# A change to a kernel

A Trainium2 kernel in raw Bass. Each change is traced through the code before it is run; then its result is given, and at the end why.

## The inputs

From the reference program:

~~~python
kernel_name = 'mk_conv_seq_d2_conv_nchw32_r4_3a845d'
~~~

The reference program's inputs, by name, type and shape:

~~~text
x: float32 [16, 32, 32, 32]
L0_conv_g_weight: float32 [512, 512]
L1_conv_mask: float32 [8, 1, 64, 64]
L1_conv_dw_weight: float32 [32, 1, 3, 3]
L1_conv_pw_weight: float32 [32, 32, 1, 1]
~~~

## The kernel

This version passes the check below.

~~~python
import concourse.bass as bass
from concourse import mybir
from contextlib import ExitStack
def build(nc, x, g_weight, dw_weight, pw_weight, out):
    f32 = mybir.dt.float32
    ALU = mybir.AluOpType
    ACT = mybir.ActivationFunctionType
    N, C, H, W = x.shape
    QUADS = 4
    P = QUADS * C
    G = N // QUADS
    K = 8
    HP, WP = H // K, W // K
    BANK = 512
    PAD = 3
    CW = W + 2 * PAD
    AW = W + 2
    TAPS = 3
    SHIFTS = (1, 3)
    DIRS = ((1, 1), (1, 0), (1, -1), (0, 1))
    ND = len(DIRS)
    PLANES = [(s * dy, s * dx) for s in SHIFTS for dy, dx in DIRS]
    NP = len(PLANES)
    SLOT = (0, 1, 2, 0, 1, 1, 0, 2)
    SLOTS = 3
    T = HP + 1
    DIRECT = [0] * (T - 2) + [G // 2, 0]
    WARM_BEFORE_W, WARM_BEFORE_X = 2, 3
    DVE_PLANES = 3
    S_ROWS = [(max(0, K * t - PAD), min(H, K * (t + 1) - PAD)) for t in range(T)]
    V_ROWS = [(max(0, K * t - PAD - 1), min(H, K * (t + 1) - PAD - 1)) for t in range(T)]
    V_ROWS[T - 1] = (V_ROWS[T - 1][0], H)
    gw_v = g_weight.rearrange("(o w) i -> o (w i)", w=WP)
    x_v = x.rearrange("n c (h k) x -> (c h) n (k x)", h=HP)
    dw_v = dw_weight.rearrange("(r c) a i j -> r c (a i j)", r=1).to_broadcast([QUADS, C, TAPS * TAPS])
    pw_v = pw_weight.rearrange("o (r c) a b -> o r (c a b)", r=1).to_broadcast([C, QUADS, C])
    out_v = out.rearrange("(g q) c y x -> (q c) g (y x)", q=QUADS)
    with ExitStack() as ctx:
        def sb(name, shape):
            return ctx.enter_context(nc.sbuf_tensor(name, shape, f32))
        def sem(name):
            return ctx.enter_context(nc.semaphore(name))
        in_window = [QUADS * (G - DIRECT[t]) * (v1 - v0) * AW for t, (v0, v1) in enumerate(V_ROWS)]
        window_at = [0] * (T - 1) + [max(in_window)]
        stage_at = max(window_at[-1] + in_window[-1], N * K * W + WP * C * HP * WP)
        early = sb("early", [P, stage_at + 2 * G * K * W])
        x_sb = early[:, 0:N * K * W].rearrange("p (n f) -> p n f", n=N)
        w_at = N * K * W
        w_sb = early[:, w_at:w_at + WP * C * HP * WP].rearrange("p (m i k) -> p m k i", m=WP, k=WP)
        wt_at = w_at + WP * C * HP * WP
        wT = early[:, wt_at:wt_at + WP * WP * P].rearrange("p (k m o) -> p k m o", k=WP, m=WP)
        wT_h = early[:, wt_at:wt_at + WP * WP * P].rearrange("p (k m c h) -> p k m h c", k=WP, m=WP, h=HP)
        window = [early[:, at:at + n].rearrange("p (q g f) -> p q g f", q=QUADS, g=G - d)
                  for at, n, d in zip(window_at, in_window, DIRECT)]
        stage = [early[:, stage_at + i * G * K * W:stage_at + (i + 1) * G * K * W] for i in range(2)]
        cen = sb("cen", [P, G, H + 2 * PAD, CW])
        att = sb("att", [P, G, H + 2, AW])
        u = [sb(f"u{j}", [P, G, (H if dy else K) + dy, W + abs(dx)]) for j, (dy, dx) in enumerate(PLANES)]
        m1 = sb("m1", [P, G * K * W])
        m3 = sb("m3", [P, G * K * W])
        eye = sb("eye", [P, (2 * WP - 1) * P])
        pw_sb = sb("pw_sb", [C, QUADS, C])
        dw_sb = sb("dw_sb", [P, TAPS * TAPS])
        w_tap = sb("w_tap", [P, TAPS * TAPS, C])
        w_block = sb("w_block", [P, TAPS * TAPS, P])
        wc = sb("wc", [P, TAPS, C])
        slots = ctx.enter_context(nc.psum_tensor("slots", [P, SLOTS * 2 * BANK], f32))
        acc = ctx.enter_context(nc.psum_tensor("acc", [P, 2 * BANK], f32))
        w_loaded = sem("w_loaded")
        x_loaded = sem("x_loaded")
        taps_loaded = sem("taps_loaded")
        window_loaded = sem("window_loaded")
        window_loaded_pool = sem("window_loaded_pool")
        last_window_dve = sem("last_window_dve")
        last_window_act = sem("last_window_act")
        windows_padded = sem("windows_padded")
        wc_padded = sem("wc_padded")
        stored = [sem("stored_0"), sem("stored_1")]
        eye_zeroed = sem("eye_zeroed")
        eye_ready = sem("eye_ready")
        cen_padded = sem("cen_padded")
        att_padded = sem("att_padded")
        w_turned = sem("w_turned")
        wT_ready = sem("wT_ready")
        pw_turned = sem("pw_turned")
        w_tap_ready = sem("w_tap_ready")
        wc_ready = sem("wc_ready")
        w_block_zeroed = sem("w_block_zeroed")
        w_block_ready = sem("w_block_ready")
        mixed = sem("mixed")
        cen_ready = sem("cen_ready")
        u_ready = sem("u_ready")
        u_ready_dve = sem("u_ready_dve")
        u_copied = sem("u_copied")
        multiplied = sem("multiplied")
        compared = sem("compared")
        weighed = sem("weighed")
        att_ready = sem("att_ready")
        convolved = sem("convolved")
        sigmoid_ready = sem("sigmoid_ready")
        gate_ready = sem("gate_ready")
        gated_pool = sem("gated_pool")
        gated = sem("gated")
        def rows(t):
            return S_ROWS[t][1] - S_ROWS[t][0]
        def u_new(j, t):
            dy = PLANES[j][0]
            r0, r1 = S_ROWS[t]
            return (r0 + (dy if t else 0), r1 + dy)
        def u_rows(j, r0, r1, col, t):
            base = 0 if PLANES[j][0] else S_ROWS[t][0]
            return u[j][:, :, r0 - base:r1 - base, col:col + W]
        def subtract(eng, j, t):
            dy, dx = PLANES[j]
            r0, r1 = u_new(j, t)
            left, wide = PAD + min(0, dx), W + abs(dx)
            base = 0 if dy else S_ROWS[t][0]
            return eng.tensor_tensor(
                u[j][:, :, r0 - base:r1 - base, :],
                cen[:, :, PAD + r0:PAD + r1, left:left + wide],
                cen[:, :, PAD + r0 - dy:PAD + r1 - dy, left - dx:left - dx + wide], ALU.subtract)
        def here(j, t):
            return u_rows(j, *S_ROWS[t], max(0, -PLANES[j][1]), t)
        def ahead(j, t):
            dy, dx = PLANES[j]
            r0, r1 = S_ROWS[t]
            return u_rows(j, r0 + dy, r1 + dy, max(0, dx), t)
        def packed(ap, n_rows):
            return ap[:, 0:G * n_rows * W].rearrange("p (g y x) -> p g y x", g=G, x=W)
        def slot(j, t):
            return slots[:, SLOT[j] * 2 * BANK:SLOT[j] * 2 * BANK + G * rows(t) * W]
        def slot_px(j, t):
            return slot(j, t).rearrange("p (g y x) -> p g y x", g=G, x=W)
        def n_compared(j, t):
            return NP * t - 2 * t + (ND - 1) * (j // ND) + j % ND
        def wait_slot(eng, j, t):
            before = [i for i in range(j) if SLOT[i] == SLOT[j]]
            if not before and t == 0:
                eng.wait_ge(wc_ready, 1)
                return
            i, t = (before[-1], t) if before else (max(i for i in range(NP) if SLOT[i] == SLOT[j]), t - 1)
            if i == NP - 1:
                eng.wait_ge(att_ready, t + 1)
            elif i % ND == 0:
                eng.wait_ge(multiplied, NP * t + i + 1)
            else:
                eng.wait_ge(compared, n_compared(i, t))
        PARTS = QUADS * TAPS
        SP_PARTS = [PARTS] * (T - 2) + [7, 0]
        DVE_LAST, ACT_LAST = range(0, 7), range(7, PARTS)
        def conv(t):
            return slots if t == T - 1 else acc
        def result(eng, t):
            r0, r1 = V_ROWS[t]
            eng.wait_ge(gate_ready, t + 1)
            gate_px = packed(stage[t % 2], r1 - r0)
            return eng.tensor_tensor(gate_px, gate_px, cen[:, :, PAD + r0:PAD + r1, PAD:PAD + W], ALU.mult)
        def part(t, n):
            r0, r1 = V_ROWS[t]
            q, i = divmod(n, TAPS)
            return (window[t][C * i:C * (i + 1), q],
                    att[C * q:C * (q + 1), DIRECT[t]:G, r0 + i:r1 + i, :].rearrange("p g y x -> p g (y x)"))
        block = ctx.enter_context(nc.Block())
        @block.sync
        def _(sp):
            sp.dma_start(early[:, w_at:wt_at], gw_v).then_inc(w_loaded, 16)
            sp.dma_start(pw_sb[:], pw_v).then_inc(taps_loaded, 16)
            sp.dma_start(dw_sb[:], dw_v).then_inc(taps_loaded, 16)
            sp.dma_start(x_sb, x_v).then_inc(x_loaded, 16)
            def store(t):
                r0, r1 = V_ROWS[t]
                if t < T - 2:
                    sp.wait_ge(gated_pool, t + 1)
                else:
                    sp.wait_ge(gated, t - (T - 2) + 1)
                sp.dma_start(out_v[:, :, r0 * W:r1 * W],
                             stage[t % 2][:, 0:G * (r1 - r0) * W].rearrange("p (g f) -> p g f", g=G)
                             ).then_inc(stored[t % 2], 16)
            sp.wait_ge(att_padded, 1)
            sp.wait_ge(mixed, 2 * HP)
            n = window_at[-1] + in_window[-1]
            r = -(-n // ((WP - 1) * P))
            sp.dma_start(early[TAPS * C:P, 0:n].rearrange("p (r f) -> p r f", r=r),
                         eye[TAPS * C:P, 0:n // r].rearrange("p (r f) -> p r f", r=1).to_broadcast(
                             [P - TAPS * C, r, n // r])).then_inc(windows_padded, 16)
            for t in range(T):
                if 1 <= t < T - 1:
                    sp.wait_ge(convolved, t)
                sp.wait_ge(att_ready, t + 1)
                for n in range(SP_PARTS[t]):
                    sp.dma_start(*part(t, n)).then_inc(window_loaded, 16)
                if t >= 1:
                    store(t - 1)
            store(T - 1)
            sp.wait_ge(stored[0], 16 * ((T + 1) // 2))
            sp.wait_ge(stored[1], 16 * (T // 2))
        @block.gpsimd
        def _(pool):
            nc.gpsimd.memset(eye[:], 0.0).then_inc(eye_zeroed, 1)
            pool.wait_ge(eye_zeroed, 1)
            mid = eye[:, (WP - 1) * P:WP * P]
            nc.gpsimd.affine_select(out=mid, in_=mid, compare_op=ALU.not_equal, fill=1.0, base=0,
                                    pattern=[[-1, P]], channel_multiplier=1).then_inc(eye_ready, 1)
            nc.gpsimd.memset(w_block[:], 0.0).then_inc(w_block_zeroed, 1)
            for edge in (att[:, :, 0, :], att[:, :, H + 1, :], att[:, :, 1:H + 1, 0], att[:, :, 1:H + 1, W + 1]):
                last = nc.gpsimd.memset(edge, 0.0)
            last.then_inc(att_padded, 1)
            pool.wait_ge(cen_padded, 1)
            for t in range(T):
                pool.wait_ge(cen_ready, min(2 * HP, 2 * (t + 1)))
                for j in range(DVE_PLANES if t == 0 else 0, NP):
                    if PLANES[j][0] == 0 and t >= 1:
                        pool.wait_ge(multiplied, NP * (t - 1) + j + 1)
                    subtract(nc.gpsimd, j, t).then_inc(u_ready, 1)
                if 2 <= t < T - 1:
                    result(pool, t - 2).then_inc(gated_pool, 1)
            t = T - 2
            pool.wait_ge(att_ready, t + 1)
            pool.wait_ge(convolved, t)
            for n in range(SP_PARTS[t], PARTS):
                pool.dma_start(*part(t, n)).then_inc(window_loaded_pool, 16)
            result(pool, T - 3).then_inc(gated_pool, 1)
        @block.scalar
        def _(act):
            def move_mixed(half):
                h = half // 2
                if half == 0:
                    act.wait_ge(cen_padded, 1)
                act.wait_ge(mixed, half + 1)
                for w in (2 * (half % 2), 2 * (half % 2) + 1):
                    last = nc.scalar.activation(
                        cen[:, :, PAD + K * h:PAD + K * (h + 1), PAD + K * w:PAD + K * (w + 1)],
                        acc[:, w * G * K * K:(w + 1) * G * K * K].rearrange("p (g y x) -> p g y x", g=G, x=K),
                        ACT.Copy)
                last.then_inc(cen_ready, 1)
            def copy_ahead(j, t):
                if t == 0 and j < DVE_PLANES:
                    act.wait_ge(u_ready_dve, j + 1)
                else:
                    act.wait_ge(u_ready, NP * t + j + 1 - DVE_PLANES)
                wait_slot(act, j, t)
                nc.scalar.activation(slot_px(j, t), ahead(j, t), ACT.Copy).then_inc(u_copied, 1)
            def gate(t):
                n = G * (V_ROWS[t][1] - V_ROWS[t][0]) * W
                act.wait_ge(convolved, t + 1)
                nc.scalar.activation(conv(t)[:, 0:n], conv(t)[:, 0:n], ACT.Sigmoid).then_inc(sigmoid_ready, 1)
                act.wait_ge(sigmoid_ready, t + 1)
                if t >= 2:
                    act.wait_ge(stored[t % 2], 16 * (t // 2))
                nc.scalar.activation(stage[t % 2][:, 0:n], conv(t)[:, 0:n], ACT.Copy, bias=1.0).then_inc(gate_ready, 1)
            between = {(0, 1): 2, (0, 3): 3, (0, 6): 4, (1, 0): 5, (1, 2): 6, (1, 4): 7}
            move_mixed(0)
            move_mixed(1)
            for t in range(T):
                for j in range(NP):
                    copy_ahead(j, t)
                    if (t, j) in between:
                        move_mixed(between[t, j])
                    if j == ND - 1 and t >= 2:
                        gate(t - 2)
            act.wait_ge(att_ready, T)
            for n in ACT_LAST:
                last = nc.scalar.activation(*part(T - 1, n), ACT.Copy)
            last.then_inc(last_window_act, 1)
            gate(T - 2)
            gate(T - 1)
        @block.vector
        def _(dve):
            for edge in (cen[:, :, 0:PAD, :], cen[:, :, PAD + H:, :],
                         cen[:, :, PAD:PAD + H, 0:PAD], cen[:, :, PAD:PAD + H, PAD + W:]):
                last = nc.vector.memset(edge, 0.0)
            last.then_inc(cen_padded, 1)
            nc.vector.memset(wc[TAPS * C:P], 0.0).then_inc(wc_padded, 1)
            dve.wait_ge(eye_ready, 1)
            for k in range(WP):
                dve.wait_ge(w_turned, k + 1)
                nc.vector.tensor_tensor(
                    wT[:, k].rearrange("p m o -> p (m o)"), slots[:, k * BANK:(k + 1) * BANK],
                    eye[:, (WP - 1 - k) * P:(2 * WP - 1 - k) * P], ALU.add).then_inc(wT_ready, 1)
            dve.wait_ge(taps_loaded, 32)
            dve.wait_ge(pw_turned, 1)
            pwT = slots[:, 4 * BANK:4 * BANK + C]
            nc.vector.scalar_tensor_tensor(
                w_tap[:], pwT.rearrange("p (r c) -> p r c", r=1).to_broadcast([P, TAPS * TAPS, C]), -0.5,
                dw_sb[:].rearrange("p (k r) -> p k r", r=1).to_broadcast([P, TAPS * TAPS, C]),
                ALU.mult, ALU.mult).then_inc(w_tap_ready, 1)
            dve.wait_ge(w_tap_ready, 1)
            for i in range(TAPS):
                last = nc.vector.tensor_copy(wc[C * i:C * (i + 1)], w_tap[C * i:C * (i + 1), TAPS * i:TAPS * (i + 1)])
            last.then_inc(wc_ready, 1)
            dve.wait_ge(w_block_zeroed, 1)
            for q in range(QUADS):
                last = nc.vector.tensor_copy(w_block[C * q:C * (q + 1), :, C * q:C * (q + 1)], w_tap[C * q:C * (q + 1)])
            last.then_inc(w_block_ready, 1)
            def multiply(j, t):
                dve.wait_ge(u_copied, NP * t + j + 1)
                if j % ND == 0:
                    m = (m1, m3)[j // ND]
                    nc.vector.tensor_tensor(packed(m, rows(t)), slot_px(j, t), here(j, t),
                                            ALU.mult).then_inc(multiplied, 1)
                else:
                    nc.vector.tensor_tensor(slot_px(j, t), slot_px(j, t), here(j, t),
                                            ALU.mult).then_inc(multiplied, 1)
            def compare(j, t, done):
                n = G * rows(t) * W
                m = (m1, m3)[j // ND]
                dve.wait_ge(multiplied, done)
                if j % ND > 1:
                    dve.wait_ge(compared, n_compared(j, t) - 1)
                dst = slot(j, t) if j == NP - 1 else m[:, 0:n]
                nc.vector.tensor_tensor(dst, slot(j, t), m[:, 0:n], ALU.max).then_inc(compared, 1)
            dve.wait_ge(cen_ready, 2)
            for j in range(min(2, DVE_PLANES)):
                subtract(nc.vector, j, 0).then_inc(u_ready_dve, 1)
            for t in range(T):
                for what, j in (("m", 0), ("m", 1), ("m", 2), ("x", 1), ("m", 3), ("x", 2), ("m", 4), ("x", 3),
                                ("m", 5), ("m", 6), ("x", 5), ("m", 7), ("x", 6), ("x", 7)):
                    if what == "m":
                        if t == 0 and j + 2 < DVE_PLANES:
                            subtract(nc.vector, j + 2, 0).then_inc(u_ready_dve, 1)
                        multiply(j, t)
                    else:
                        compare(j, t, NP * t + j + 1)
                n = G * rows(t) * W
                dve.wait_ge(compared, n_compared(NP - 1, t))
                nc.vector.scalar_tensor_tensor(m3[:, 0:n], m1[:, 0:n], 3.0, slot(NP - 1, t), ALU.mult,
                                               ALU.add).then_inc(weighed, 1)
                nc.vector.scalar_tensor_tensor(slot(NP - 1, t), slot(NP - 1, t), 3.0, m1[:, 0:n], ALU.mult,
                                               ALU.add).then_inc(weighed, 1)
                r0, r1 = S_ROWS[t]
                dve.wait_ge(weighed, 2 * (t + 1))
                nc.vector.tensor_tensor(att[:, :, 1 + r0:1 + r1, 1:1 + W], slot_px(NP - 1, t),
                                        packed(m3, rows(t)), ALU.min).then_inc(att_ready, 1)
            for n in DVE_LAST:
                if n == DVE_LAST[0]:
                    dve.wait_ge(att_ready, T)
                last = nc.vector.tensor_copy(*part(T - 1, n))
            last.then_inc(last_window_dve, 1)
            for t in (T - 2, T - 1):
                result(dve, t).then_inc(gated, 1)
        @block.tensor
        def _(pe):
            pe.wait_ge(eye_ready, 1)
            def warm(n):
                for _ in range(n):
                    nc.tensor.matmul(acc[:, 0:BANK], eye[:, 0:P], eye[:, 0:BANK], start=True, stop=True)
            warm(WARM_BEFORE_W)
            pe.wait_ge(w_loaded, 16)
            ident = eye[:, (WP - 1) * P:WP * P]
            for k in range(WP):
                for m in range(WP):
                    at = (k * WP + m) * P
                    last = nc.tensor.transpose(slots[:, at:at + P], w_sb[:, m, k], ident)
                last.then_inc(w_turned, 1)
            pe.wait_ge(taps_loaded, 32)
            nc.tensor.transpose(slots[:, 4 * BANK:4 * BANK + C],
                                pw_sb[:].rearrange("p i c -> p (i c)"), ident[0:C, 0:C]).then_inc(pw_turned, 1)
            pe.wait_ge(wT_ready, WP)
            warm(WARM_BEFORE_X)
            pe.wait_ge(x_loaded, 16)
            x_q = early[:, 0:N * K * W].rearrange("p (g q k w j) -> p q w g k j", g=G, q=QUADS, k=K, w=WP)
            for h in range(HP):
                for w in range(WP):
                    half = 2 * h + w // 2
                    if w % 2 == 0 and half >= 2:
                        pe.wait_ge(cen_ready, half - 1)
                    for k in range(WP):
                        for q in range(QUADS):
                            last = nc.tensor.matmul(
                                acc[C * q:C * (q + 1), w * G * K * K:(w + 1) * G * K * K],
                                wT_h[:, k, w, h], x_q[:, q, k],
                                start=k == 0, stop=k == WP - 1)
                    if w % 2:
                        last.then_inc(mixed, 1)
            pe.wait_ge(wc_ready, 1)
            pe.wait_ge(wc_padded, 1)
            pe.wait_ge(windows_padded, 16)
            pe.wait_ge(cen_ready, 2 * HP)
            for t in range(T):
                r0, r1 = V_ROWS[t]
                n_img = BANK // ((r1 - r0) * W)
                if 1 <= t < T - 1:
                    pe.wait_ge(gate_ready, t)
                if DIRECT[t]:
                    pe.wait_ge(w_block_ready, 1)
                    pe.wait_ge(att_ready, t + 1)
                for b in range(DIRECT[t] // n_img):
                    for tap in range(TAPS * TAPS):
                        dy, dx = divmod(tap, TAPS)
                        nc.tensor.matmul(
                            conv(t)[:, b * BANK:(b + 1) * BANK], w_block[:, tap],
                            att[:, b * n_img:(b + 1) * n_img, r0 + dy:r1 + dy, dx:dx + W],
                            start=tap == 0, stop=tap == TAPS * TAPS - 1)
                pe.wait_ge(window_loaded, 16 * sum(SP_PARTS[:t + 1]))
                if t == T - 2:
                    pe.wait_ge(window_loaded_pool, 16 * (PARTS - SP_PARTS[t]))
                if t == T - 1:
                    pe.wait_ge(last_window_dve, 1)
                    pe.wait_ge(last_window_act, 1)
                for b in range(DIRECT[t] // n_img, G // n_img):
                    g0 = b * n_img - DIRECT[t]
                    for i in range(TAPS):
                        for q in range(QUADS):
                            src = window[t][:, q, g0:g0 + n_img].rearrange("p g (y x) -> p g y x", x=AW)
                            last = nc.tensor.matmul(
                                conv(t)[C * q:C * (q + 1), b * BANK:(b + 1) * BANK], wc[:, i, :],
                                src[:, :, :, i:i + W], start=i == 0, stop=i == TAPS - 1)
                last.then_inc(convolved, 1)
_INS = ['x', 'L0_conv_g_weight', 'L1_conv_dw_weight', 'L1_conv_pw_weight']
_OUTS = [((16, 32, 32, 32), 'float32')]
def kernel(**inputs):
    import numpy as _np
    import concourse.bacc as _bacc
    from concourse import mybir as _mybir
    from concourse.bass_utils import run_bass_kernel_spmd as _run
    nc = _bacc.Bacc("TRN2", target_bir_lowering=False, num_devices=1)
    arrays, args = {}, []
    for name in _INS:
        a = _np.ascontiguousarray(inputs[name])
        arrays[f"in_{name}_dram"] = a
        args.append(nc.dram_tensor(f"in_{name}_dram", a.shape, _mybir.dt.from_np(a.dtype), kind="ExternalInput").ap())
    for i, (shape, dtype) in enumerate(_OUTS):
        dt = _mybir.dt.from_np(_np.dtype(dtype))
        args.append(nc.dram_tensor(f"out_{i}_dram", shape, dt, kind="ExternalOutput").ap())
    build(nc, *args)
    r = _run(nc, [arrays], core_ids=[0])
    return r.results[0]["out_0_dram"]
~~~

## The check

Each version is built for the chip and then run in the instruction-level simulator with its race detector on. The run must end, and the outputs must be finite and agree with the reference within bounds. A version can fail by a data race, a semaphore race, a deadlock, NaN or inf, wrong values, a read of memory that it has not written, or a refusal by the build. The simulator fills memory that was never written with NaN and refuses most reads of bytes that still belong to an earlier tile. The race detector takes semaphore waits and drains, with what follows from them, as order. Queue order serves between TensorE's matmuls and transposes, except in the row-tile case below; on another engine it does not order a compute instruction's write after an earlier compute instruction's read, whatever the distance. It also counts as data races, when nothing orders them, two engines on one PSUM bank and 32-partition quadrant, reads included; two matmuls from different row tiles of one tiling mode into one bank and quadrant; and two Pool instructions in which different Q7 cores both read or both write the same 16 partitions, the cores being counted from each operand's start partition. A wait on an engine's compute instruction covers its earlier compute instructions. Most reads of SBUF or PSUM bytes last written under another tensor's name are refused, padding included.

## Change 1, to the kernel above

~~~diff
--- before.py
+++ after.py
@@ -21,15 +21,23 @@
     ND = len(DIRS)
     PLANES = [(s * dy, s * dx) for s in SHIFTS for dy, dx in DIRS]
     NP = len(PLANES)
-    SLOT = (0, 1, 2, 0, 1, 1, 0, 2)
+    SLOT = (0, 1, 0, 2, 1, 0, 2, 1)
+    SUM_SLOT = 2
     SLOTS = 3
     T = HP + 1
-    DIRECT = [0] * (T - 2) + [G // 2, 0]
+    S_ROWS = [(max(0, K * t - PAD), min(H, K * (t + 1) - PAD)) for t in range(T)]
+    SR = BANK // (G * W)
+    STRIPS = H // SR
+    LAST = STRIPS - 1
+    AFTER = [min(t for t in range(T) if S_ROWS[t][1] >= min(H, SR * (s + 1) + 1)) for s in range(STRIPS)]
+    UNITS = [(0,), (1, 2), (3, 4), (5,), (6,), (7,)]
+    POOL_UNITS = 4
+    UNIT_OF = [u for u, strips in enumerate(UNITS) for _ in strips]
+    PE_SUMS = range(1, T - 1)
     WARM_BEFORE_W, WARM_BEFORE_X = 2, 3
-    DVE_PLANES = 3
-    S_ROWS = [(max(0, K * t - PAD), min(H, K * (t + 1) - PAD)) for t in range(T)]
-    V_ROWS = [(max(0, K * t - PAD - 1), min(H, K * (t + 1) - PAD - 1)) for t in range(T)]
-    V_ROWS[T - 1] = (V_ROWS[T - 1][0], H)
+    WARM_BEFORE_STRIP = {5: 2}
+    N_STAGES = 3
+    DVE_SUBTRACTS = [(0, 0), (0, 1), (0, 2)]
     gw_v = g_weight.rearrange("(o w) i -> o (w i)", w=WP)
     x_v = x.rearrange("n c (h k) x -> (c h) n (k x)", h=HP)
     dw_v = dw_weight.rearrange("(r c) a i j -> r c (a i j)", r=1).to_broadcast([QUADS, C, TAPS * TAPS])
@@ -40,42 +48,41 @@
             return ctx.enter_context(nc.sbuf_tensor(name, shape, f32))
         def sem(name):
             return ctx.enter_context(nc.semaphore(name))
-        in_window = [QUADS * (G - DIRECT[t]) * (v1 - v0) * AW for t, (v0, v1) in enumerate(V_ROWS)]
-        window_at = [0] * (T - 1) + [max(in_window)]
-        stage_at = max(window_at[-1] + in_window[-1], N * K * W + WP * C * HP * WP)
-        early = sb("early", [P, stage_at + 2 * G * K * W])
+        IN_WINDOW = QUADS * SR * G * AW
+        N_WINDOWS = 3
+        stage_at = max(N_WINDOWS * IN_WINDOW, N * K * W + WP * C * HP * WP)
+        early = sb("early", [P, stage_at + N_STAGES * G * K * W])
         x_sb = early[:, 0:N * K * W].rearrange("p (n f) -> p n f", n=N)
         w_at = N * K * W
         w_sb = early[:, w_at:w_at + WP * C * HP * WP].rearrange("p (m i k) -> p m k i", m=WP, k=WP)
         wt_at = w_at + WP * C * HP * WP
         wT = early[:, wt_at:wt_at + WP * WP * P].rearrange("p (k m o) -> p k m o", k=WP, m=WP)
         wT_h = early[:, wt_at:wt_at + WP * WP * P].rearrange("p (k m c h) -> p k m h c", k=WP, m=WP, h=HP)
-        window = [early[:, at:at + n].rearrange("p (q g f) -> p q g f", q=QUADS, g=G - d)
-                  for at, n, d in zip(window_at, in_window, DIRECT)]
-        stage = [early[:, stage_at + i * G * K * W:stage_at + (i + 1) * G * K * W] for i in range(2)]
-        cen = sb("cen", [P, G, H + 2 * PAD, CW])
-        att = sb("att", [P, G, H + 2, AW])
-        u = [sb(f"u{j}", [P, G, (H if dy else K) + dy, W + abs(dx)]) for j, (dy, dx) in enumerate(PLANES)]
+        window = [early[:, i * IN_WINDOW:(i + 1) * IN_WINDOW].rearrange("p (q f) -> p q f", q=QUADS)
+                  for i in range(N_WINDOWS)]
+        stage = [early[:, stage_at + i * G * K * W:stage_at + (i + 1) * G * K * W] for i in range(N_STAGES)]
+        cen = sb("cen", [P, H + 2 * PAD, G, CW])
+        att = sb("att", [P, H + 2, G, AW])
+        u = [sb(f"u{j}", [P, (H if dy else K) + dy, G, W + abs(dx)]) for j, (dy, dx) in enumerate(PLANES)]
         m1 = sb("m1", [P, G * K * W])
         m3 = sb("m3", [P, G * K * W])
         eye = sb("eye", [P, (2 * WP - 1) * P])
         pw_sb = sb("pw_sb", [C, QUADS, C])
         dw_sb = sb("dw_sb", [P, TAPS * TAPS])
         w_tap = sb("w_tap", [P, TAPS * TAPS, C])
-        w_block = sb("w_block", [P, TAPS * TAPS, P])
         wc = sb("wc", [P, TAPS, C])
+        wc_last = sb("wc_last", [P, TAPS, C])
         slots = ctx.enter_context(nc.psum_tensor("slots", [P, SLOTS * 2 * BANK], f32))
         acc = ctx.enter_context(nc.psum_tensor("acc", [P, 2 * BANK], f32))
         w_loaded = sem("w_loaded")
         x_loaded = sem("x_loaded")
         taps_loaded = sem("taps_loaded")
-        window_loaded = sem("window_loaded")
-        window_loaded_pool = sem("window_loaded_pool")
+        window_loaded = [sem("window_loaded_0"), sem("window_loaded_1")]
         last_window_dve = sem("last_window_dve")
         last_window_act = sem("last_window_act")
         windows_padded = sem("windows_padded")
         wc_padded = sem("wc_padded")
-        stored = [sem("stored_0"), sem("stored_1")]
+        stored = [sem(f"stored_{i}") for i in range(N_STAGES)]
         eye_zeroed = sem("eye_zeroed")
         eye_ready = sem("eye_ready")
         cen_padded = sem("cen_padded")
@@ -84,9 +91,8 @@
         wT_ready = sem("wT_ready")
         pw_turned = sem("pw_turned")
         w_tap_ready = sem("w_tap_ready")
-        wc_ready = sem("wc_ready")
-        w_block_zeroed = sem("w_block_zeroed")
-        w_block_ready = sem("w_block_ready")
+        wc_loaded = sem("wc_loaded")
+        wc_last_ready = sem("wc_last_ready")
         mixed = sem("mixed")
         cen_ready = sem("cen_ready")
         u_ready = sem("u_ready")
@@ -94,6 +100,10 @@
         u_copied = sem("u_copied")
         multiplied = sem("multiplied")
         compared = sem("compared")
+        m1_summed = sem("m1_summed")
+        m3_ready = sem("m3_ready")
+        summed = sem("summed")
+        least = sem("least")
         weighed = sem("weighed")
         att_ready = sem("att_ready")
         convolved = sem("convolved")
@@ -109,16 +119,16 @@
             return (r0 + (dy if t else 0), r1 + dy)
         def u_rows(j, r0, r1, col, t):
             base = 0 if PLANES[j][0] else S_ROWS[t][0]
-            return u[j][:, :, r0 - base:r1 - base, col:col + W]
+            return u[j][:, r0 - base:r1 - base, :, col:col + W]
         def subtract(eng, j, t):
             dy, dx = PLANES[j]
             r0, r1 = u_new(j, t)
             left, wide = PAD + min(0, dx), W + abs(dx)
             base = 0 if dy else S_ROWS[t][0]
             return eng.tensor_tensor(
-                u[j][:, :, r0 - base:r1 - base, :],
-                cen[:, :, PAD + r0:PAD + r1, left:left + wide],
-                cen[:, :, PAD + r0 - dy:PAD + r1 - dy, left - dx:left - dx + wide], ALU.subtract)
+                u[j][:, r0 - base:r1 - base],
+                cen[:, PAD + r0:PAD + r1, :, left:left + wide],
+                cen[:, PAD + r0 - dy:PAD + r1 - dy, :, left - dx:left - dx + wide], ALU.subtract)
         def here(j, t):
             return u_rows(j, *S_ROWS[t], max(0, -PLANES[j][1]), t)
         def ahead(j, t):
@@ -126,40 +136,62 @@
             r0, r1 = S_ROWS[t]
             return u_rows(j, r0 + dy, r1 + dy, max(0, dx), t)
         def packed(ap, n_rows):
-            return ap[:, 0:G * n_rows * W].rearrange("p (g y x) -> p g y x", g=G, x=W)
+            return ap[:, 0:G * n_rows * W].rearrange("p (y g x) -> p y g x", g=G, x=W)
         def slot(j, t):
             return slots[:, SLOT[j] * 2 * BANK:SLOT[j] * 2 * BANK + G * rows(t) * W]
         def slot_px(j, t):
-            return slot(j, t).rearrange("p (g y x) -> p g y x", g=G, x=W)
+            return slot(j, t).rearrange("p (y g x) -> p y g x", g=G, x=W)
         def n_compared(j, t):
             return NP * t - 2 * t + (ND - 1) * (j // ND) + j % ND
         def wait_slot(eng, j, t):
             before = [i for i in range(j) if SLOT[i] == SLOT[j]]
             if not before and t == 0:
-                eng.wait_ge(wc_ready, 1)
+                eng.wait_ge(w_tap_ready, 1)
+                return
+            if not before and t - 1 in PE_SUMS and SLOT[j] == SUM_SLOT:
+                eng.wait_ge(att_ready, t)
                 return
             i, t = (before[-1], t) if before else (max(i for i in range(NP) if SLOT[i] == SLOT[j]), t - 1)
-            if i == NP - 1:
+            if i == NP - 1 and t in PE_SUMS:
+                eng.wait_ge(least, t - PE_SUMS[0] + 1)
+            elif i == NP - 1:
                 eng.wait_ge(att_ready, t + 1)
             elif i % ND == 0:
                 eng.wait_ge(multiplied, NP * t + i + 1)
             else:
                 eng.wait_ge(compared, n_compared(i, t))
+        def att_rows(r0, r1):
+            return att[:, 1 + r0:1 + r1, :, 1:1 + W]
+        def conv_bank(s):
+            return slots[:, 0:BANK] if s == LAST else acc[:, (s + 1) % 2 * BANK:((s + 1) % 2 + 1) * BANK]
+        def unit_conv(i):
+            n = len(UNITS[i]) * BANK
+            return slots[:, 0:BANK] if UNITS[i] == (LAST,) else \
+                acc[:, (UNITS[i][0] + 1) % 2 * BANK:(UNITS[i][0] + 1) % 2 * BANK + n]
+        def unit_px(ap):
+            return ap.rearrange("p (y g x) -> p g y x", g=G, x=W)
+        def unit_rows(i):
+            return SR * UNITS[i][0], SR * (UNITS[i][-1] + 1)
+        def staged(i):
+            r0, r1 = unit_rows(i)
+            return stage[i % N_STAGES][:, 0:G * (r1 - r0) * W].rearrange("p (g y x) -> p g y x", g=G, x=W)
+        def cen_rows(i):
+            r0, r1 = unit_rows(i)
+            return cen[:, PAD + r0:PAD + r1, :, PAD:PAD + W].rearrange("p y g x -> p g y x")
+        def result(eng, i):
+            eng.wait_ge(gate_ready, i + 1)
+            return eng.tensor_tensor(staged(i), staged(i), cen_rows(i), ALU.mult)
         PARTS = QUADS * TAPS
-        SP_PARTS = [PARTS] * (T - 2) + [7, 0]
         DVE_LAST, ACT_LAST = range(0, 7), range(7, PARTS)
-        def conv(t):
-            return slots if t == T - 1 else acc
-        def result(eng, t):
-            r0, r1 = V_ROWS[t]
-            eng.wait_ge(gate_ready, t + 1)
-            gate_px = packed(stage[t % 2], r1 - r0)
-            return eng.tensor_tensor(gate_px, gate_px, cen[:, :, PAD + r0:PAD + r1, PAD:PAD + W], ALU.mult)
-        def part(t, n):
-            r0, r1 = V_ROWS[t]
+        def last_part(n):
             q, i = divmod(n, TAPS)
-            return (window[t][C * i:C * (i + 1), q],
-                    att[C * q:C * (q + 1), DIRECT[t]:G, r0 + i:r1 + i, :].rearrange("p g y x -> p g (y x)"))
+            return (window[2][C * i:C * (i + 1), q],
+                    att[C * q:C * (q + 1), SR * LAST + i:SR * LAST + i + SR].rearrange("p y g x -> p (y g x)"))
+        STORE_AFTER = {2: (0,), 4: (1,), 6: (2,)}
+        def window_source(s, q):
+            first = att[C * q:C * (q + 1), SR * s:SR * (s + 1)].rearrange("p y g x -> p (y g x)")
+            return bass.AP(tensor=first.tensor, offset=first.offset,
+                           ap=[list(first.ap[0]), [G * AW, TAPS], list(first.ap[1])])
         block = ctx.enter_context(nc.Block())
         @block.sync
         def _(sp):
@@ -167,33 +199,40 @@
             sp.dma_start(pw_sb[:], pw_v).then_inc(taps_loaded, 16)
             sp.dma_start(dw_sb[:], dw_v).then_inc(taps_loaded, 16)
             sp.dma_start(x_sb, x_v).then_inc(x_loaded, 16)
-            def store(t):
-                r0, r1 = V_ROWS[t]
-                if t < T - 2:
-                    sp.wait_ge(gated_pool, t + 1)
+            def store(i):
+                r0, r1 = unit_rows(i)
+                if i < POOL_UNITS:
+                    sp.wait_ge(gated_pool, i + 1)
                 else:
-                    sp.wait_ge(gated, t - (T - 2) + 1)
+                    sp.wait_ge(gated, i - POOL_UNITS + 1)
                 sp.dma_start(out_v[:, :, r0 * W:r1 * W],
-                             stage[t % 2][:, 0:G * (r1 - r0) * W].rearrange("p (g f) -> p g f", g=G)
-                             ).then_inc(stored[t % 2], 16)
+                             stage[i % N_STAGES][:, 0:G * (r1 - r0) * W].rearrange("p (g f) -> p g f", g=G)
+                             ).then_inc(stored[i % N_STAGES], 16)
+            sp.wait_ge(w_tap_ready, 1)
+            sp.dma_start(wc[0:TAPS * C].rearrange("p i c -> p (i c)"),
+                         w_tap[0:C].rearrange("p (d i) c -> p d (i c)", d=TAPS)).then_inc(wc_loaded, 16)
             sp.wait_ge(att_padded, 1)
             sp.wait_ge(mixed, 2 * HP)
-            n = window_at[-1] + in_window[-1]
+            n = N_WINDOWS * IN_WINDOW
             r = -(-n // ((WP - 1) * P))
             sp.dma_start(early[TAPS * C:P, 0:n].rearrange("p (r f) -> p r f", r=r),
                          eye[TAPS * C:P, 0:n // r].rearrange("p (r f) -> p r f", r=1).to_broadcast(
                              [P - TAPS * C, r, n // r])).then_inc(windows_padded, 16)
-            for t in range(T):
-                if 1 <= t < T - 1:
-                    sp.wait_ge(convolved, t)
-                sp.wait_ge(att_ready, t + 1)
-                for n in range(SP_PARTS[t]):
-                    sp.dma_start(*part(t, n)).then_inc(window_loaded, 16)
-                if t >= 1:
-                    store(t - 1)
-            store(T - 1)
-            sp.wait_ge(stored[0], 16 * ((T + 1) // 2))
-            sp.wait_ge(stored[1], 16 * (T // 2))
+            next_store = 0
+            for s in range(LAST):
+                sp.wait_ge(att_ready, AFTER[s] + 1)
+                if s >= 2:
+                    sp.wait_ge(convolved, s - 1)
+                for q in range(QUADS):
+                    sp.dma_start(window[s % 2][0:TAPS * C, q], window_source(s, q)
+                                 ).then_inc(window_loaded[s % 2], 16)
+                for i in STORE_AFTER.get(s, ()):
+                    store(i)
+                    next_store = i + 1
+            for i in range(next_store, len(UNITS)):
+                store(i)
+            for k in range(N_STAGES):
+                sp.wait_ge(stored[k], 16 * len(UNITS[k::N_STAGES]))
         @block.gpsimd
         def _(pool):
             nc.gpsimd.memset(eye[:], 0.0).then_inc(eye_zeroed, 1)
@@ -201,25 +240,23 @@
             mid = eye[:, (WP - 1) * P:WP * P]
             nc.gpsimd.affine_select(out=mid, in_=mid, compare_op=ALU.not_equal, fill=1.0, base=0,
                                     pattern=[[-1, P]], channel_multiplier=1).then_inc(eye_ready, 1)
-            nc.gpsimd.memset(w_block[:], 0.0).then_inc(w_block_zeroed, 1)
-            for edge in (att[:, :, 0, :], att[:, :, H + 1, :], att[:, :, 1:H + 1, 0], att[:, :, 1:H + 1, W + 1]):
+            for edge in (att[:, 0], att[:, H + 1], att[:, 1:H + 1, :, 0], att[:, 1:H + 1, :, W + 1]):
                 last = nc.gpsimd.memset(edge, 0.0)
             last.then_inc(att_padded, 1)
+            RESULT_AFTER = ((2, NP - 1), (3, NP - 1))
             pool.wait_ge(cen_padded, 1)
             for t in range(T):
                 pool.wait_ge(cen_ready, min(2 * HP, 2 * (t + 1)))
-                for j in range(DVE_PLANES if t == 0 else 0, NP):
+                for j in range(NP):
+                    if (t, j) in DVE_SUBTRACTS:
+                        continue
                     if PLANES[j][0] == 0 and t >= 1:
                         pool.wait_ge(multiplied, NP * (t - 1) + j + 1)
                     subtract(nc.gpsimd, j, t).then_inc(u_ready, 1)
-                if 2 <= t < T - 1:
-                    result(pool, t - 2).then_inc(gated_pool, 1)
-            t = T - 2
-            pool.wait_ge(att_ready, t + 1)
-            pool.wait_ge(convolved, t)
-            for n in range(SP_PARTS[t], PARTS):
-                pool.dma_start(*part(t, n)).then_inc(window_loaded_pool, 16)
-            result(pool, T - 3).then_inc(gated_pool, 1)
+                    if (t, j) in RESULT_AFTER:
+                        result(pool, RESULT_AFTER.index((t, j))).then_inc(gated_pool, 1)
+            for i in range(len(RESULT_AFTER), POOL_UNITS):
+                result(pool, i).then_inc(gated_pool, 1)
         @block.scalar
         def _(act):
             def move_mixed(half):
@@ -229,25 +266,28 @@
                 act.wait_ge(mixed, half + 1)
                 for w in (2 * (half % 2), 2 * (half % 2) + 1):
                     last = nc.scalar.activation(
-                        cen[:, :, PAD + K * h:PAD + K * (h + 1), PAD + K * w:PAD + K * (w + 1)],
+                        cen[:, PAD + K * h:PAD + K * (h + 1), :, PAD + K * w:PAD + K * (w + 1)].rearrange(
+                            "p y g x -> p g y x"),
                         acc[:, w * G * K * K:(w + 1) * G * K * K].rearrange("p (g y x) -> p g y x", g=G, x=K),
                         ACT.Copy)
                 last.then_inc(cen_ready, 1)
             def copy_ahead(j, t):
-                if t == 0 and j < DVE_PLANES:
-                    act.wait_ge(u_ready_dve, j + 1)
+                n_dve = len([p for p in DVE_SUBTRACTS if p <= (t, j)])
+                if (t, j) in DVE_SUBTRACTS:
+                    act.wait_ge(u_ready_dve, n_dve)
                 else:
-                    act.wait_ge(u_ready, NP * t + j + 1 - DVE_PLANES)
+                    act.wait_ge(u_ready, NP * t + j + 1 - n_dve)
                 wait_slot(act, j, t)
                 nc.scalar.activation(slot_px(j, t), ahead(j, t), ACT.Copy).then_inc(u_copied, 1)
-            def gate(t):
-                n = G * (V_ROWS[t][1] - V_ROWS[t][0]) * W
-                act.wait_ge(convolved, t + 1)
-                nc.scalar.activation(conv(t)[:, 0:n], conv(t)[:, 0:n], ACT.Sigmoid).then_inc(sigmoid_ready, 1)
-                act.wait_ge(sigmoid_ready, t + 1)
-                if t >= 2:
-                    act.wait_ge(stored[t % 2], 16 * (t // 2))
-                nc.scalar.activation(stage[t % 2][:, 0:n], conv(t)[:, 0:n], ACT.Copy, bias=1.0).then_inc(gate_ready, 1)
+            def gate(i):
+                at = unit_conv(i)
+                act.wait_ge(convolved, UNITS[i][-1] + 1)
+                nc.scalar.activation(at, at, ACT.Sigmoid).then_inc(sigmoid_ready, 1)
+                act.wait_ge(sigmoid_ready, i + 1)
+                if i >= N_STAGES:
+                    act.wait_ge(stored[i % N_STAGES], 16 * (i // N_STAGES))
+                nc.scalar.activation(staged(i), unit_px(at), ACT.Copy, bias=1.0).then_inc(gate_ready, 1)
+            GATE_AFTER = ND - 1
             between = {(0, 1): 2, (0, 3): 3, (0, 6): 4, (1, 0): 5, (1, 2): 6, (1, 4): 7}
             move_mixed(0)
             move_mixed(1)
@@ -256,21 +296,26 @@
                     copy_ahead(j, t)
                     if (t, j) in between:
                         move_mixed(between[t, j])
-                    if j == ND - 1 and t >= 2:
+                    if j == 0 and t - 1 in PE_SUMS:
+                        act.wait_ge(compared, n_compared(NP - 1, t - 1))
+                        nc.scalar.activation(m3[:, 0:G * rows(t - 1) * W], slot(NP - 1, t - 1),
+                                             ACT.Copy).then_inc(m3_ready, 1)
+                    if j == GATE_AFTER and t >= 2:
                         gate(t - 2)
             act.wait_ge(att_ready, T)
             for n in ACT_LAST:
-                last = nc.scalar.activation(*part(T - 1, n), ACT.Copy)
+                last = nc.scalar.activation(*last_part(n), ACT.Copy)
             last.then_inc(last_window_act, 1)
-            gate(T - 2)
-            gate(T - 1)
+            for i in range(T - 2, len(UNITS)):
+                gate(i)
         @block.vector
         def _(dve):
-            for edge in (cen[:, :, 0:PAD, :], cen[:, :, PAD + H:, :],
-                         cen[:, :, PAD:PAD + H, 0:PAD], cen[:, :, PAD:PAD + H, PAD + W:]):
+            for edge in (cen[:, 0:PAD], cen[:, PAD + H:],
+                         cen[:, PAD:PAD + H, :, 0:PAD], cen[:, PAD:PAD + H, :, PAD + W:]):
                 last = nc.vector.memset(edge, 0.0)
             last.then_inc(cen_padded, 1)
-            nc.vector.memset(wc[TAPS * C:P], 0.0).then_inc(wc_padded, 1)
+            nc.vector.memset(wc[TAPS * C:P], 0.0)
+            nc.vector.memset(wc_last[TAPS * C:P], 0.0).then_inc(wc_padded, 1)
             dve.wait_ge(eye_ready, 1)
             for k in range(WP):
                 dve.wait_ge(w_turned, k + 1)
@@ -286,16 +331,14 @@
                 ALU.mult, ALU.mult).then_inc(w_tap_ready, 1)
             dve.wait_ge(w_tap_ready, 1)
             for i in range(TAPS):
-                last = nc.vector.tensor_copy(wc[C * i:C * (i + 1)], w_tap[C * i:C * (i + 1), TAPS * i:TAPS * (i + 1)])
-            last.then_inc(wc_ready, 1)
-            dve.wait_ge(w_block_zeroed, 1)
-            for q in range(QUADS):
-                last = nc.vector.tensor_copy(w_block[C * q:C * (q + 1), :, C * q:C * (q + 1)], w_tap[C * q:C * (q + 1)])
-            last.then_inc(w_block_ready, 1)
+                last = nc.vector.tensor_copy(wc_last[C * i:C * (i + 1)], w_tap[C * i:C * (i + 1), TAPS * i:TAPS * (i + 1)])
+            last.then_inc(wc_last_ready, 1)
             def multiply(j, t):
                 dve.wait_ge(u_copied, NP * t + j + 1)
                 if j % ND == 0:
                     m = (m1, m3)[j // ND]
+                    if j == 0 and t - 1 in PE_SUMS:
+                        dve.wait_ge(m1_summed, t - PE_SUMS[0])
                     nc.vector.tensor_tensor(packed(m, rows(t)), slot_px(j, t), here(j, t),
                                             ALU.mult).then_inc(multiplied, 1)
                 else:
@@ -309,35 +352,52 @@
                     dve.wait_ge(compared, n_compared(j, t) - 1)
                 dst = slot(j, t) if j == NP - 1 else m[:, 0:n]
                 nc.vector.tensor_tensor(dst, slot(j, t), m[:, 0:n], ALU.max).then_inc(compared, 1)
+            ORDER = (("m", 0), ("m", 1), ("finish", 0), ("x", 1), ("m", 2), ("m", 3), ("x", 2), ("m", 4), ("x", 3),
+                     ("m", 5), ("m", 6), ("x", 5), ("m", 7), ("x", 6), ("x", 7))
+            n_weighed = 0
             dve.wait_ge(cen_ready, 2)
-            for j in range(min(2, DVE_PLANES)):
+            for j in range(2):
                 subtract(nc.vector, j, 0).then_inc(u_ready_dve, 1)
+            def finish(t):
+                dve.wait_ge(least, t - PE_SUMS[0] + 1)
+                dve.wait_ge(summed, t - PE_SUMS[0] + 1)
+                n = G * rows(t) * W
+                at = slots[:, SUM_SLOT * 2 * BANK:SUM_SLOT * 2 * BANK + n]
+                here_att = att_rows(*S_ROWS[t])
+                nc.vector.scalar_tensor_tensor(here_att, here_att, 2.0,
+                                               packed(at, rows(t)),
+                                               ALU.mult, ALU.add).then_inc(att_ready, 1)
             for t in range(T):
-                for what, j in (("m", 0), ("m", 1), ("m", 2), ("x", 1), ("m", 3), ("x", 2), ("m", 4), ("x", 3),
-                                ("m", 5), ("m", 6), ("x", 5), ("m", 7), ("x", 6), ("x", 7)):
+                for what, j in ORDER:
                     if what == "m":
-                        if t == 0 and j + 2 < DVE_PLANES:
-                            subtract(nc.vector, j + 2, 0).then_inc(u_ready_dve, 1)
+                        if (t, j + 2) in DVE_SUBTRACTS:
+                            subtract(nc.vector, j + 2, t).then_inc(u_ready_dve, 1)
                         multiply(j, t)
-                    else:
+                    elif what == "x":
                         compare(j, t, NP * t + j + 1)
+                    elif t - 1 in PE_SUMS:
+                        finish(t - 1)
                 n = G * rows(t) * W
                 dve.wait_ge(compared, n_compared(NP - 1, t))
+                if t in PE_SUMS:
+                    nc.vector.tensor_tensor(att_rows(*S_ROWS[t]), slot_px(NP - 1, t), packed(m1, rows(t)),
+                                            ALU.min).then_inc(least, 1)
+                    continue
                 nc.vector.scalar_tensor_tensor(m3[:, 0:n], m1[:, 0:n], 3.0, slot(NP - 1, t), ALU.mult,
                                                ALU.add).then_inc(weighed, 1)
                 nc.vector.scalar_tensor_tensor(slot(NP - 1, t), slot(NP - 1, t), 3.0, m1[:, 0:n], ALU.mult,
                                                ALU.add).then_inc(weighed, 1)
-                r0, r1 = S_ROWS[t]
-                dve.wait_ge(weighed, 2 * (t + 1))
-                nc.vector.tensor_tensor(att[:, :, 1 + r0:1 + r1, 1:1 + W], slot_px(NP - 1, t),
-                                        packed(m3, rows(t)), ALU.min).then_inc(att_ready, 1)
+                n_weighed += 2
+                dve.wait_ge(weighed, n_weighed)
+                nc.vector.tensor_tensor(att_rows(*S_ROWS[t]), slot_px(NP - 1, t), packed(m3, rows(t)),
+                                        ALU.min).then_inc(att_ready, 1)
             for n in DVE_LAST:
                 if n == DVE_LAST[0]:
                     dve.wait_ge(att_ready, T)
-                last = nc.vector.tensor_copy(*part(T - 1, n))
+                last = nc.vector.tensor_copy(*last_part(n))
             last.then_inc(last_window_dve, 1)
-            for t in (T - 2, T - 1):
-                result(dve, t).then_inc(gated, 1)
+            for i in range(POOL_UNITS, len(UNITS)):
+                result(dve, i).then_inc(gated, 1)
         @block.tensor
         def _(pe):
             pe.wait_ge(eye_ready, 1)
@@ -372,40 +432,48 @@
                                 start=k == 0, stop=k == WP - 1)
                     if w % 2:
                         last.then_inc(mixed, 1)
-            pe.wait_ge(wc_ready, 1)
             pe.wait_ge(wc_padded, 1)
+            pe.wait_ge(wc_loaded, 16)
+            pe.wait_ge(wc_last_ready, 1)
             pe.wait_ge(windows_padded, 16)
             pe.wait_ge(cen_ready, 2 * HP)
-            for t in range(T):
-                r0, r1 = V_ROWS[t]
-                n_img = BANK // ((r1 - r0) * W)
-                if 1 <= t < T - 1:
-                    pe.wait_ge(gate_ready, t)
-                if DIRECT[t]:
-                    pe.wait_ge(w_block_ready, 1)
-                    pe.wait_ge(att_ready, t + 1)
-                for b in range(DIRECT[t] // n_img):
-                    for tap in range(TAPS * TAPS):
-                        dy, dx = divmod(tap, TAPS)
-                        nc.tensor.matmul(
-                            conv(t)[:, b * BANK:(b + 1) * BANK], w_block[:, tap],
-                            att[:, b * n_img:(b + 1) * n_img, r0 + dy:r1 + dy, dx:dx + W],
-                            start=tap == 0, stop=tap == TAPS * TAPS - 1)
-                pe.wait_ge(window_loaded, 16 * sum(SP_PARTS[:t + 1]))
-                if t == T - 2:
-                    pe.wait_ge(window_loaded_pool, 16 * (PARTS - SP_PARTS[t]))
-                if t == T - 1:
+            def add_maxima(t):
+                n = G * rows(t) * W
+                banks = [(b, min(n, b + BANK)) for b in range(0, n, BANK)]
+                pe.wait_ge(compared, n_compared(max(i for i in range(NP) if SLOT[i] == SUM_SLOT), t))
+                for m in (m1, m3):
+                    if m is m3:
+                        pe.wait_ge(m3_ready, t - PE_SUMS[0] + 1)
+                    for b0, b1 in banks:
+                        last = nc.tensor.matmul(slots[:, SUM_SLOT * 2 * BANK + b0:SUM_SLOT * 2 * BANK + b1], ident,
+                                                m[:, b0:b1], start=m is m1, stop=m is m3)
+                    last.then_inc(m1_summed if m is m1 else summed, 1)
+            STRIP_AFTER_SUM = (0, 3, 5)
+            def convolve(s):
+                i = UNIT_OF[s]
+                if s != LAST and s >= 2 and UNIT_OF[s - 2] != i:
+                    pe.wait_ge(gate_ready, UNIT_OF[s - 2] + 1)
+                at = conv_bank(s)
+                for _ in range(WARM_BEFORE_STRIP.get(s, 0)):
+                    nc.tensor.matmul(at, ident, eye[:, 0:BANK], start=True, stop=True)
+                if s == LAST:
                     pe.wait_ge(last_window_dve, 1)
                     pe.wait_ge(last_window_act, 1)
-                for b in range(DIRECT[t] // n_img, G // n_img):
-                    g0 = b * n_img - DIRECT[t]
-                    for i in range(TAPS):
-                        for q in range(QUADS):
-                            src = window[t][:, q, g0:g0 + n_img].rearrange("p g (y x) -> p g y x", x=AW)
-                            last = nc.tensor.matmul(
-                                conv(t)[C * q:C * (q + 1), b * BANK:(b + 1) * BANK], wc[:, i, :],
-                                src[:, :, :, i:i + W], start=i == 0, stop=i == TAPS - 1)
+                    src_window, weights = window[2], wc_last
+                else:
+                    pe.wait_ge(window_loaded[s % 2], 16 * QUADS * (s // 2 + 1))
+                    src_window, weights = window[s % 2], wc
+                for i in range(TAPS):
+                    for q in range(QUADS):
+                        src = src_window[:, q].rearrange("p (y g x) -> p y g x", g=G, x=AW)
+                        last = nc.tensor.matmul(at[C * q:C * (q + 1)], weights[:, i, :], src[:, :, :, i:i + W],
+                                                start=i == 0, stop=i == TAPS - 1)
                 last.then_inc(convolved, 1)
+            for s in range(STRIPS):
+                for t in PE_SUMS:
+                    if STRIP_AFTER_SUM[t - PE_SUMS[0]] == s:
+                        add_maxima(t)
+                convolve(s)
 _INS = ['x', 'L0_conv_g_weight', 'L1_conv_dw_weight', 'L1_conv_pw_weight']
 _OUTS = [((16, 32, 32, 32), 'float32')]
 def kernel(**inputs):
~~~

### Trace

1. The diff, hunk by hunk.
   - Constants: `SLOT` becomes (0,1,0,2,1,0,2,1), `SUM_SLOT = 2`; strips, units, `PE_SUMS = range(1, T-1)`.
   - Buffers: `early` gets three windows and three stages; `cen`, `att` and `u` become row-major over images; `w_block` goes and `wc_last` comes.
   - Semaphores: `window_loaded` and `stored` become lists; `m1_summed`, `m3_ready`, `summed`, `least`, `wc_loaded` and `wc_last_ready` are new.
   - Helpers: `wait_slot`, `conv_bank`, `staged`, `window_source` (a hand-built access pattern).
   - SP: a DMA for `wc`, one DMA per quad for windows, stores per unit.
   - Pool: results moved. ACT: copies the final slot to `m3`, gates per unit. DVE: `min` into `att`, later `finish`. PE: `add_maxima` and `convolve` per strip.

2. Numbers. G=4, T=5, NP=8; `S_ROWS` = (0,5),(5,13),(13,21),(21,29),(29,32). SR=4, STRIPS=8, LAST=7. `AFTER` = 0,1,1,2,2,3,3,4. `PE_SUMS` = 1,2,3. Each slot has two banks: slot 0 is banks 0-1, slot 1 is 2-3, slot 2 is 4-5, `acc` is 6-7.

3. Space. `IN_WINDOW` = 4·4·4·34 = 2176; three make 6528, so `stage_at` = 6528 and `early` = 9600 floats. Before, `stage_at` was also 4352+2176 = 6528, with 8576 floats in all. Growth is 4096 bytes plus 384 for `wc_last`, minus 4608 for `w_block`: 128 bytes fewer. It still fits.
   The total: early 38400, cen 23104, att 18496, u 117568, m1 and m3 8192, eye 3584, pw_sb 512, dw_sb 36, w_tap 1152, wc and wc_last 768 sum to 211812, below about 212,800.

4. Padding DMA: n=6528, r = ceil(6528/384) = 17 and 17·384 = 6528 exactly, so partitions 96..127 of all three windows are zeroed from `eye`'s zero columns. `mixed` at 8 orders it after the PE reads of `x_sb` and `wT`.

5. Does the window DMA place taps where the weights expect them? `window_source` has dims [32 partitions], [136, 3], [1, 544]; the destination is 96 partitions by 544. Flattened, destination partition is 3c+d. The `wc` DMA sends `w_tap[c, d]` to row 3c+d with (i c) behind it. The two agree. The steps after dim 0 stay inside one partition of `att`, as the Trainium skill's DMA page requires. Strip 6 reads padded rows 24..29, inside 34. The shapes differ with equal counts; the printed lines do not show whether the builder minds.

6. Window reuse. Strip s>=2 waits `convolved` at s-1, so strip s-2 is done. `window_loaded[s % 2]` reaches 64·(s//2+1) only with all four DMAs of each strip. Strip 1 needs attention rows to 8, and `AFTER[1]`=1 gives 12. Closed.

7. Can the chain lock? PE runs `add_maxima(1)`, strips 0,1,2, `add_maxima(2)`, 3,4, `add_maxima(3)`, 5,6,7. For t=2, DVE's first multiply waits `m1_summed` 1, which needs only `compared` from t=1. `finish(1)` needs `m3_ready` 1, issued by ACT after `copy_ahead(0, 2)`. Strip 2 needs `gate_ready` 1 from ACT at (2,3), which needs strip 0, available after `att_ready` 1. DVE at t=3 needs `m1_summed` 2, after strip 2. Strip 3 needs `gate_ready` 2 from (3,3), with `add_maxima(2)` already issued. Strip 5 needs `gate_ready` 3 from (4,3), after strip 4. Store 0 needs Pool after (2,7), store 1 after (3,7). The cycle never closes; no hang.

8. The sum. PE writes slot 2 with m1 (start) then m3 (stop), by bank: t=1 has 1024 columns, two banks, each with its own first matmul. It waits `compared` of plane 6, the last reader of slot 2. `copy_ahead(3, t+1)` waits `att_ready` t+1 in count, which is `finish(t)`. `finish` computes 2·min(m1,m3)+m1+m3, equal to min(3m1+m3, 3m3+m1). The algebra holds.

9. The final maximum now has two readers. DVE at the end of t=1: `dve.wait_ge(compared, n_compared(NP - 1, t))`, then `tensor_tensor(att_rows(*S_ROWS[t]), slot_px(NP - 1, t), packed(m1, rows(t)), ALU.min).then_inc(least, 1)`. ACT at (2,0): `act.wait_ge(compared, n_compared(NP - 1, t - 1))`, then `activation(m3..., slot(NP - 1, t - 1), ACT.Copy).then_inc(m3_ready, 1)`. `SLOT[7]`=1, so both read banks 2-3, all 128 partitions. n_compared(7,1) = 8-2+3+3 = 12 for both.
   Question: does anything else put one reader behind the other?

10. ACT before that read: `copy_ahead(0, 2)` waits `u_ready` for plane 0 of t=2, then `wait_slot(0, 2)`. Slot 0 was last held by plane 5, so the wait is `compared` at n_compared(5,1)=10. Pool's plane 0 has dy=1 and waits no `multiplied`; its earlier waits reach `multiplied`, never `least`. So ACT is not behind `least` 1. DVE's `min` waits `compared` only; `m3_ready` is waited for by PE alone, in `add_maxima`, whose `summed` reaches DVE only in the later `finish(1)`. Both readers are released by the same increment, with no order between them. The Trainium skill's PSUM page states that ScalarE and VectorE reads of one bank and quadrant collide, reads against reads included. The same pair recurs at t=2 and t=3.

11. A second gap at the same place: ACT's `copy_ahead(1, 2)` writes slot 1 after its own read of slot 1 for `m3`. Its waits are `u_ready`, `least` 1 and nothing on `m3_ready`. ACT queue order does not serve for a write after a read under the check, so this too is unordered.

12. Remaining places. `acc` banks: strip 0 bank 1, strips 1 and 2 banks 0 and 1, the latter behind `gate_ready` 1. Stage reuse for unit 3 waits `stored[0]` 16. `wc_last` is written for all 128 partitions before PE reads. m1's rewrite waits `m1_summed`; m3's next rewrite follows `finish`, which waits `summed`. These close.

13. Weighing: no build refusal or hang is established, and values are right by the algebra. The unordered ACT and DVE reads of banks 2-3 at the end of t=1 lie on every schedule, well before the output, with the ACT write-after-read behind them. The expected first failure is a data race, a PSUM bank conflict.

Verdict before the run: it fails with a data race (chance of passing: 6 in 100).

### Result

The version failed with a data race.

~~~text
PsumBankConflict: PSUM bank conflict (core 0): Activation READ(slots) and the earlier DVE READ(slots) both use PSUM bank 2, partitions 0-31, and nothing orders them: the earlier instruction is DVE instruction #49 and engine Activation is only synchronized with DVE instructions through #48.
Prior Instruction I-470 : DVE TensorTensor wait:S[compared]>=12 out=[dt.float32@att_set+817:[[4624, 128], [34, 32], [1, 32]]] in=[dt.float32@slots_set+1024:[[3072, 128], [1, 1024]], dt.float32@m1_set:[[1024, 128], [1, 1024]]] op=AluOpType.min  update:S[least]++1
Current Instruction I-265 : ACT Activation wait:S[compared]>=12 out=[dt.float32@m3_set:[[1024, 128], [1, 1024]]] in=[dt.float32@slots_set+1024:[[3072, 128], [1, 1024]], 0, 1, 0] func=ActivationFunctionType.Copy  update:S[m3_ready]++1
~~~

## Trying a fix

Steps 9 to 11 found it: DVE #49 (I-470, `least`) and ACT I-265 both read bank 2 behind `compared>=12`. ACT must wait `least`, and its next slot 1 write `m3_ready`. DVE's `min` reads `m1` likewise before `multiply(0, t)` overwrites it, so that needs `least`.

~~~diff
--- before.py
+++ after.py
@@ -155,4 +155,5 @@
             if i == NP - 1 and t in PE_SUMS:
                 eng.wait_ge(least, t - PE_SUMS[0] + 1)
+                eng.wait_ge(m3_ready, t - PE_SUMS[0] + 1)
             elif i == NP - 1:
                 eng.wait_ge(att_ready, t + 1)
@@ -298,5 +299,5 @@
                         move_mixed(between[t, j])
                     if j == 0 and t - 1 in PE_SUMS:
-                        act.wait_ge(compared, n_compared(NP - 1, t - 1))
+                        act.wait_ge(least, t - PE_SUMS[0])
                         nc.scalar.activation(m3[:, 0:G * rows(t - 1) * W], slot(NP - 1, t - 1),
                                              ACT.Copy).then_inc(m3_ready, 1)
@@ -340,4 +341,5 @@
                     if j == 0 and t - 1 in PE_SUMS:
                         dve.wait_ge(m1_summed, t - PE_SUMS[0])
+                        dve.wait_ge(least, t - PE_SUMS[0])
                     nc.vector.tensor_tensor(packed(m, rows(t)), slot_px(j, t), here(j, t),
                                             ALU.mult).then_inc(multiplied, 1)
~~~

At t = 2, 3, 4 the waits count 1, 2, 3, and each awaited increment is issued earlier: `least` at the end of the previous block, `m3_ready` before `copy_ahead(1, t)`. The two reads are then ordered and no cycle arises. The `least` wait also covers `compared`, since `min` waited for it. No space changes. The remaining risk is a fault hidden behind this one, such as the overlapping source pattern of the window DMA. Chance of passing: 86 in 100.

The patched version passed the check.

The pass confirms the three waits together: the copy into `m3` now follows the `min`, which cures the reported conflict. The waits on `m3_ready` and on `least` in `multiply` were not tested alone, so no run shows that they are needed; the check's rule on a write after an earlier read asks for both. With `m3_ready` awaited, the `least` wait in `wait_slot` is redundant. Given up are the overlap of the two reads and, on ACT and DVE, that of each next write with the read before it; the change stays whole. The patched version was not run on a chip.

## Why change 1 failed

The deciding rule comes from the check and from the Trainium skill's PSUM page: ScalarE and VectorE may not access one bank and quadrant at once, two reads included. The page reports that such reads raise `PSUM_COLLISION` and mostly return wrong data. In the starting kernel no ACT copy read this maximum, so DVE was its only reader. A chip would be harmed whenever the two reads overlap; not run there.

The trace in hindsight. Steps 9 and 10 decided it. Step 11's write-after-read in slot 1 follows from the check's rule but was not reported; the patched version closes it with the wait on `m3_ready`.

Step 1 is false in "`window_loaded` and `stored` become lists": `stored` already was one, and it grows from two entries to three. Step 7 is false in "needs only `compared` from t=1": PE also waits `wc_padded`, `wc_loaded`, `wc_last_ready`, `windows_padded` and `cen_ready` 8 before `add_maxima(1)`; none closes a cycle. Step 12 is false in "These close" for `m1`: the DVE `min` reads `m1`, and `multiply(0, t + 1)` rewrites it after waits on `u_copied` and `m1_summed` only, neither of which covers the `min`. By the check's rule on a write after a read, that was a further gap, not reported, which the added wait on `least` closes.

Step 5's doubt about differing shapes is settled by the pass, which keeps those DMAs.

To carry over. When a change lets a second engine read a PSUM result, check that the two readers are ordered with each other and not merely released by the same semaphore count, since reads in one bank and quadrant also collide.
